# A change to a kernel

A Trainium2 kernel in raw Bass. Each change is traced through the code before it is run; then its result is given, and at the end why.

## The inputs

From the reference program:

~~~python
kernel_name = 'mk_early_fusion_d1_tok_img768_r4_ad33c6'
~~~

The reference program's inputs, by name, type and shape:

~~~text
x: float32 [4, 3, 64, 64]
txt: float32 [4, 128, 192]
L0_tok_W0: float32 [64, 48]
L0_tok_b0: float32 [64]
L0_tok_W1: float32 [64, 192]
L0_tok_b1: float32 [64]
L0_tok_W2: float32 [64, 768]
L0_tok_b2: float32 [64]
L0_tok_Wf: float32 [192, 192]
L0_tok_bf: float32 [192]
L0_tok_idx0: int32 [4096]
L0_tok_idx1: int32 [1024]
L0_tok_idx2: int32 [256]
L0_attn_in_proj_w: float32 [384, 192]
L0_attn_conv_w: float32 [192, 1, 4]
L0_attn_conv_b: float32 [192]
L0_attn_dt_w: float32 [192, 192]
L0_attn_dt_b: float32 [192]
L0_attn_B_w: float32 [16, 192]
L0_attn_C_w: float32 [16, 192]
L0_attn_A_log: float32 [192, 16]
L0_attn_D_param: float32 [192]
L0_attn_out_w: float32 [192, 192]
L0_attn_ln_g: float32 [192]
L0_attn_ln_b: float32 [192]
L0_ffn_Wr: float32 [8, 192]
L0_ffn_Wi: float32 [8, 768, 192]
L0_ffn_bi: float32 [8, 768]
L0_ffn_Wo: float32 [8, 192, 768]
L0_ffn_bo: float32 [8, 192]
~~~

## The kernel

This version passes the check below. Parts that the changes do not touch are left out, as marked.

~~~python
from contextlib import ExitStack
import concourse.bass as bass
import numpy as np
from concourse import mybir
F32 = mybir.dt.float32
BF16 = mybir.dt.bfloat16
I32 = mybir.dt.int32
U32 = mybir.dt.uint32
ALU = mybir.AluOpType
ACT = mybir.ActivationFunctionType
AX_X = mybir.AxisListType.X
P = 128
NB = 4
C = 192
CB = C - P
NJ = 3
L = NJ * P
NT = NJ * NB
EMB = 64
GROUP = 16
# ... lines 21 to 23 left out
S = 16
K = 4
U = 2 * L
E = 8
# ... lines 28 to 34 left out
CHUNK = P + K - 1
# ... lines 36 to 52 left out
C_ROW = C_ID + P
C_NEG = C_ROW + 2 * S
# ... lines 55 to 60 left out
C_LOG = C_EPS + 1
N_CST = C_LOG + len(LOG1P_PAIRS)
# ... lines 63 to 68 left out
H_W, H_CB, H_DTB, H_D, H_A = 0, 4, 5, 6, 7
# ... lines 70 to 73 left out
    for pair in range(2):
        for part in range(3):
# ... lines 76 to 97 left out
def interpolation(n_in, copies):
    pos = np.clip((np.arange(N_IMG) + 0.5) * (n_in / N_IMG) - 0.5, 0, n_in - 1)
    lo = np.floor(pos).astype(int)
    hi = np.minimum(lo + 1, n_in - 1)
# ... lines 102 to 108 left out
def build(nc, d, out):
    with ExitStack() as ctx:
        def sb(name, shape, dt=F32):
            return ctx.enter_context(nc.sbuf_tensor(name, shape, dt))
        def sem(name):
            return ctx.enter_context(nc.semaphore(name))
        cst = sb("cst", [P, N_CST])
# ... lines 116 to 118 left out
        b12 = sb("b12", [P, 1])
        warm_act = sb("warm_act", [P, 1])
        b0 = sb("b0", [EMB, 1])
        ip_a = sb("ip_a", [P, 2 * C])
        ip_b = sb("ip_b", [P, 2 * C])
# ... lines 124 to 126 left out
        wr = sb("wr", [P, 2, E])
        gb_c = sb("gb_c", [P, 2, 2])
        w_rt = sb("w_rt", [P, 2, 2 * E])
        w_b = sb("w_b", [P, 2, E])
        w_two = sb("w_two", [P, 2, 2 * E])
        g_sum = sb("g_sum", [P, E])
        b_sum = sb("b_sum", [P, E])
# ... lines 134 to 146 left out
        xt_a = sb("xt_a", [P, NB * P])
        xt_b = sb("xt_b", [P, 2 * P])
# ... lines 149 to 151 left out
        b_parts = sb("b_parts", [P, 2, L], BF16)
# ... lines 153 to 172 left out
        def early(parts, n):
            nonlocal taken
            taken += n
            assert taken <= (E - LATE) * W_E
            return w_all[0:parts, taken - n:taken]
        g0 = early(P, G0 * 12).rearrange("p (d r) -> p d r", d=G0)
        g1 = early(P, G1 * 48).rearrange("p (d r) -> p d r", d=G1)
# ... lines 180 to 189 stand in the diff
        w2T = early(PATCH[2], GROUP * EMB).rearrange("p (k e) -> p k e", k=GROUP)
        w0T = early(PATCH[0] * GROUP, EMB)
        w1T = early(96, 2 * EMB).rearrange("p (k e) -> p k e", k=2)
        wf_hi = early(P, C)
        wf_lo = early(EMB + 1, C)
        owt_a = early(P, C)
        owt_b = early(CB, C)
        ones_p = early(P, P)
# ... lines 198 to 204 left out
        hcs = [scan_buffer(6 * P) for _ in range(2)]
        c_sb = [scan_buffer(6 * P) for _ in range(RING)]
        squares = [scan_buffer(6 * CHUNK) for _ in LOG1P_PAIRS]
        rest = scan_buffer(2 * CHUNK)
        bc_rows = scan_buffer(2 * CHUNK)
# ... lines 210 to 253 left out
        ps = ctx.enter_context(nc.psum_tensor("ps", [P, 8, 512], F32))
# ... lines 255 to 266 left out
        ld_mix = sem("ld_mix")
        ld_exp = sem("ld_exp")
        gath12 = sem("gath12")
# ... lines 270 to 275 stand in the diff
        patch_sb = sem("patch_sb")
        fine_ps = sem("fine_ps")
        fine_sb = sem("fine_sb")
        fused_ps = sem("fused_ps")
        fused_sb = sem("fused_sb")
# ... lines 281 to 287 left out
        xn_ready = sem("xn_ready")
        xt_ps = sem("xt_ps")
        xt_ready = sem("xt_ready")
        x_ps = sem("x_ps")
        x_out = sem("x_out")
        z_ps = sem("z_ps")
        z_ready = sem("z_ready")
# ... lines 295 to 298 left out
        bc_copied = sem("bc_copied")
        bc_stored = sem("bc_stored")
        split_step = sem("split_step")
        abs_rdy = sem("abs_ready")
        linear_rdy = sem("linear_ready")
# ... lines 304 to 310 left out
        lead_set = sem("lead_set")
# ... lines 312 to 331 left out
        ones_set = sem("ones_set")
        w_sum_ps = sem("w_sum_ps")
        owt_ps = sem("owt_ps")
        owt_rdy = sem("owt_rdy")
        w_rt_step = sem("w_rt_step")
        rows_ps = sem("rows_ps")
        rows_rdy = sem("rows_rdy")
# ... lines 339 to 361 left out
        down_ps = sem("down_ps")
        y_rdy = sem("y_rdy")
        y_sent = sem("y_sent")
# ... lines 365 to 374 stand in the diff
            return at % 6 == 5
        def pool_drives(at):
            return (at + 1) // 6
        def vector_drives(at):
            return at + 1 - pool_drives(at)
        def run_of(t3, n):
            lo, hi = RUNS[n]
            return (t3[:, 0:NB, lo:hi].rearrange("p (b k) n -> p b k n", b=2), t3[:, NB:6, lo:hi])
# ... lines 383 to 390 left out
        def x_high(n):
            return (3, 0) if n < 2 else (5, 256)
        def xt_bank(n):
# ... lines 394 to 399 stand in the diff
            return (0, 1, 2) if jt == 0 else (5, 4, 4)
        def six(b):
            return ps[:, b:b + 2, :].rearrange("p b n -> p (b n)")[:, 256:1024].rearrange("p (q n) -> p q n", q=6)
# ... lines 403 to 439 left out
        def _(sp):
# ... lines 441 to 460 left out
            def store_bc(n):
                sp.wait_ge(bc_copied, n + 1)
                lo, hi = RUNS[n]
# ... lines 464 to 540 left out
        def _(pool):
            pool.wait_ge(ld_idx, 16)
            def gather(dst, table, col, signal):
                pool.indirect_dma_start(dst, None, d[table], bass.IndirectOffsetOnAxis(
                    ap=gidx[:, col:col + 1].bitcast(U32), axis=0)).then_inc(signal, 16)
            for n in range(G2):
                gather(g2[:, n, :], "pix2", G0 + G1 + n, gath12)
# ... lines 548 to 554 stand in the diff
                nc.gpsimd.tensor_tensor(h_tok[:, JS[n], :, :], h_tok[:, JS[n], :, :],
                                        ln_gb[:, 1:2, :].to_broadcast([P, NB, C]), ALU.add).then_inc(hb_rdy, 1)
            def inserted_work(n, s):
                if n == 0:
                    if s == 4:
                        pool.wait_ge(xn_ready, 3)
                    elif s == 7:
                        pool.wait_ge(conv_step, 8 * 3)
                    elif s == 11:
                        pool.wait_ge(split_step, 5 * 3)
# ... lines 565 to 596 left out
            for i in range(MT):
# ... lines 598 to 606 left out
                pool.indirect_dma_start(sum_dram, bass.IndirectOffsetOnAxis(
                    ap=tok_row[:, i:i + 1].bitcast(U32), axis=0), y_out[:, i % 2, :], None,
                    compute_op=ALU.add).then_inc(y_sent, 16)
        @block.tensor
        def _(pe):
            def coarse_transposes():
                pe.wait_ge(rearr, 1)
                for b in range(NB):
                    mm = nc.tensor.transpose(ps[0:96, 0, P * b:P * b + P], r1[:, 96 * b:96 * b + 96], ident)
                mm.then_inc(coarse_ps, 1)
                for n in range(G2):
# ... lines 618 to 653 stand in the diff
                for o, ch in ((ps[:, 5, 0:E], slice(0, P)), (ps[0:CB, 5, E:2 * E], slice(P, C)),
                              (ps[CB:P, 5, E:2 * E], slice(P, C))):
                    nc.tensor.matmul(o, owt_a[:, ch], w_rt[:, 0, E:2 * E], start=True, stop=False)
                    mm = nc.tensor.matmul(o, owt_b[:, ch], w_rt[0:CB, 1, E:2 * E], start=False, stop=True)
                mm.then_inc(mixed_ps, 1)
            def coarse_levels():
                pe.wait_ge(ld_tok, 16 * N_TOK)
                pe.wait_ge(coarse_sb, 3)
                for kh in range(2):
                    nc.tensor.matmul(ps[0:EMB, 0, 0:256], w1T[:, kh, :], t1[:, 256 * kh:256 * kh + 256],
                                     start=(kh == 0), stop=(kh == 1))
                for k in range(GROUP):
                    mm = nc.tensor.matmul(ps[EMB:2 * EMB, 1, 0:64], w2T[:, k, :], t2[:, 64 * k:64 * k + 64],
                                          start=(k == 0), stop=(k == GROUP - 1))
# ... lines 668 to 679 stand in the diff
                pe.wait_ge(rearr, 2 + jt)
                if jt:
                    pe.wait_ge(abs_rdy, 4)
                    pe.wait_ge(linear_rdy, 4)
                for b in range(NB):
                    mm = nc.tensor.transpose(ps[0:48, patch_bank(jt)[0], P * b:P * b + P],
                                             r0[:, 48 * (NB * jt + b):48 * (NB * jt + b) + 48], ident)
                mm.then_inc(patch_ps, 1)
# ... lines 688 to 694 stand in the diff
                pe.wait_ge(coarse_sb, 7)
                if jt == 0:
                    pe.wait_ge(abs_rdy, 2)
                    pe.wait_ge(linear_rdy, 2)
                    pe.wait_ge(bc_copied, 1)
# ... lines 700 to 702 left out
                for h in range(2):
                    nc.tensor.matmul(ps[:, patch_bank(jt)[2] + h, 0:2 * C], i12[:, P * jt:P * jt + P],
                                     z12[:, 2 * C * h:2 * C * h + 2 * C], start=True, stop=False, skip_group_check=True)
            def fused_tokens(jt):
                pe.wait_ge(fine_sb, jt + 1)
                for b in range(NB):
                    mm = nc.tensor.matmul(ps[:, patch_bank(jt)[2] + b // 2, C * (b % 2):C * (b % 2) + C],
# ... lines 710 to 722 stand in the diff
                    for pair in range(2):
                        hb = CB * pair
                        mm = nc.tensor.matmul(ps[hb:hb + CB, b64, P * i:P * i + P], xn[:, j, 2 * pair + i, P:C], ident,
                                              start=True, stop=True)
                mm.then_inc(xt_ps, 1)
# ... lines 728 to 747 stand in the diff
                if n == 1:
                    pe.wait_ge(abs_rdy, 2)
                    pe.wait_ge(linear_rdy, 2)
                low_done, done = project(0, n, [ps[:, 4 + pair, 0:256] for pair in range(2)], *x_high(n))
                low_done.then_inc(x_ps, 1)
# ... lines 753 to 755 left out
            def u_rows(pair, n):
                hb, t = 64 * pair, slice(*RUNS[n])
# ... lines 758 to 760 left out
            def dt_low(n):
# ... lines 762 to 766 left out
                for pair in range(2):
                    hb = 64 * pair
                    mm = nc.tensor.matmul(o[pair], dw[hb:hb + 64, 1, 0:P], u_rows(pair, n)[1],
                                          start=False, stop=True, skip_group_check=True)
                mm.then_inc(dt_ps, 1)
            def dt_high_and_bc(n):
                bank = (3, 2) if n < 2 else (4, 5)
                if n == 1:
                    pe.wait_ge(fused_sb, 1)
                if n == 2:
# ... lines 777 to 783 stand in the diff
                                         start=True, stop=False, skip_group_check=True)
                    for pair in range(2):
                        hb = 64 * pair
                        mm = nc.tensor.matmul(two(ps[hb:hb + 64, bank[k], 0:2 * width(n)]), w[k][1][hb:hb + 64],
                                              u_rows(pair, n)[1], start=False, stop=True, skip_group_check=True)
                    mm.then_inc(dt_ps if k == 0 else bc_ps, 1)
            def keep_warm(n, bank):
                for _ in range(n):
                    nc.tensor.matmul(ps[:, bank, 0:256], ident, cst[:, 0:256], start=True, stop=True)
            pe.wait_ge(ld_cst, 16)
            keep_warm(WARM["input weights"], 0)
            norm_transposes(0)
# ... lines 796 to 812 stand in the diff
            keep_warm(1, 7)
# ... lines 814 to 820 stand in the diff
            pe.wait_ge(x_out, 4)
            dt_low(1)
# ... lines 823 to 828 stand in the diff
                if by_pool(at):
                    return
                if at >= 2:
# ... lines 832 to 834 left out
                if s == 0:
                    pe.wait_ge(split_step, 5 * min(n + 2, 3))
                o, b = inner(wide(p)), chunk(b_parts, n)
# ... lines 838 to 841 left out
            def skip_term(n):
                if n == 0:
                    pe.wait_ge(diag_rdy, 1)
                    pe.wait_ge(z_ready, 2)
# ... lines 846 to 881 left out
            def out_projection(j, i):
# ... lines 883 to 887 left out
                for b in (i, 2 + i):
                    hb = 64 * (b // 2)
# ... lines 890 to 902 left out
            for at in range(STEPS):
                n, s = at // S, at % S
                spread_b(at)
                if n == 0:
                    if s == 1:
                        filler(4)
                        fine_level(1)
                    elif s == 2:
# ... lines 911 to 916 stand in the diff
                        x_projection(2)
                    elif s == 8:
                        pe.wait_ge(x_out, 6)
                        token_rows(2, 4, 0)
                        z_projection(2, 4)
                    elif s == 10:
                        pe.wait_ge(z_ready, 3)
# ... lines 924 to 1041 left out
        def _(act):
            def coarse_order():
                act.wait_ge(gath12, 16 * (G2 + G1))
                nc.scalar.activation(r1.rearrange("p (b d c) -> p d b c", b=NB, d=G1),
                                     g1.rearrange("p d (b c) -> p d b c", b=NB), ACT.Copy).then_inc(rearr, 1)
            def load_table(func):
                nc.scalar.activation(warm_act[:, :], cst[:, C_EPS:C_EPS + 1], func)
            def coarse_transposed():
                act.wait_ge(coarse_ps, 1)
                nc.scalar.activation(t1.rearrange("p (k b t) -> p b k t", k=2, b=NB),
                                     ps[0:96, 0, :].rearrange("p (b k t) -> p b k t", b=NB, k=2), ACT.Copy)\
                    .then_inc(coarse_sb, 1)
                act.wait_ge(coarse_ps, 2)
                for n in range(G2):
                    nc.scalar.activation(t2[:, 512 * n:512 * n + 512].rearrange("p (k b t) -> p b k t", k=8, b=NB),
                                         ps[0:48, 1 + n, :].rearrange("p (b k t) -> p b k t", b=NB, k=8), ACT.Copy)\
                        .then_inc(coarse_sb, 1)
# ... lines 1059 to 1066 stand in the diff
                    nc.scalar.activation(z12[:, 2 * C * h:2 * C * h + 2 * C], ps[0:80, 6 + h, 0:2 * C], ACT.Copy)\
# ... lines 1068 to 1093 stand in the diff
                    ACT.Copy).then_inc(rearr, 1)
            def patches_transposed(jt):
                act.wait_ge(patch_ps, jt + 1)
                nc.scalar.activation(t0[:, 512 * jt:512 * jt + 512], ps[0:48, patch_bank(jt)[0], :], ACT.Copy).then_inc(patch_sb, 1)
            def fine_level(jt):
                act.wait_ge(fine_ps, jt + 1)
                if jt:
                    act.wait_ge(fused_ps, jt)
                nc.scalar.activation(ycat_lo[0:EMB, :], ps[0:EMB, patch_bank(jt)[1], :], ACT.Identity,
                                     bias=b0[:, 0:1]).then_inc(fine_sb, 1)
            def fused_tokens(jt):
                act.wait_ge(fused_ps, jt + 1)
                o = patch_bank(jt)[2]
                if jt == 0:
# ... lines 1108 to 1110 left out
                    nc.scalar.activation(h_tok[:, jt, 0:2, :].rearrange("p b c -> p (b c)"), ps[:, o, 0:2 * C], ACT.Copy)\
                        .then_inc(fused_sb, 1)
                    return
                nc.scalar.activation(h_tok[:, jt, :, :].rearrange("p (h b) c -> p h (b c)", h=2), ps[:, o:o + 2, 0:2 * C],
                                     ACT.Copy).then_inc(fused_sb, 1)
            def deviation(n):
                norm, j = NORMS[n]
                act.wait_ge(mean_rdy, n + 1)
                t = slice(NB * j, NB * j + NB)
                nc.scalar.activation(std[:, norm, t], mv[:, norm, t, 1], ACT.Sqrt, bias=cst[:, C_EPS:C_EPS + 1])\
# ... lines 1121 to 1131 stand in the diff
                b, at = x_high(n)
                act.wait_ge(x_ps, 2 * n + (2 if n == 2 else 1))
                nc.scalar.activation(x3[:, 0:NB, t].rearrange("p (b k) n -> p b k n", b=2),
                                     ps[:, 4:6, 0:256].rearrange("p b (k n) -> p b k n", k=2), ACT.Copy).then_inc(x_out, 1)
                act.wait_ge(x_ps, 2 * n + 2)
                nc.scalar.activation(x3[:, NB:6, t], ps[:, b, at:at + 256].rearrange("p (k n) -> p k n", k=2),
                                     ACT.Copy).then_inc(x_out, 1)
            def gate_of(n, bank):
                act.wait_ge(z_ps, n + 1)
                nc.scalar.activation(chunk(z3, JS[n]), six(bank), ACT.Silu).then_inc(z_ready, 1)
            def convolved_part(n, g):
                act.wait_ge(conv_step, 8 * n + K * (g + 1))
                nc.scalar.activation(run_of(u3, n)[g], run_of(y3, n)[g], ACT.Silu,
                                     bias=chan[:, g, H_CB:H_CB + 1]).then_inc(u_ready, 1)
# ... lines 1146 to 1148 left out
            def absolute(n, g):
                act.wait_ge(dt_ps, 2 * n + g + 1)
                nc.scalar.activation(run_of(dt3, n)[g], dt_bank(n)[g], ACT.Abs,
                                     bias=chan[:, g, H_DTB:H_DTB + 1]).then_inc(abs_rdy, 1)
            def linear(n, g):
                nc.scalar.activation(run_of(dtu3, n)[g], dt_bank(n)[g], ACT.Relu,
                                     bias=chan[:, g, H_DTB:H_DTB + 1]).then_inc(linear_rdy, 1)
            def b_and_c_rows(n):
                act.wait_ge(bc_ps, n + 1)
                if n:
                    act.wait_ge(split_step, 5 * n)
                    act.wait_ge(bc_stored, 32 * n)
                nc.scalar.activation(bc_rows[:, 0:2 * width(n)], bc_bank(n), ACT.Copy).then_inc(bc_copied, 1)
            def exponential(n):
                act.wait_ge(abs_rdy, 2 * n + 2)
                e = dt3[:, :, RUNS[n][0]:RUNS[n][1]]
                nc.scalar.activation(e, e, ACT.Exp, scale=-1.0).then_inc(exp_rdy, 1)
            def squares_of(n, start=0, stop=len(LOG1P_PAIRS)):
                act.wait_ge(exp_rdy, n + 1)
                if n:
                    act.wait_ge(log_step, 4 * n)
                for i in range(start, stop):
                    nc.scalar.activation(packed(squares[i], n, 6), dt3[:, :, RUNS[n][0]:RUNS[n][1]], ACT.Square,
                                         bias=cst[:, C_LOG + i:C_LOG + i + 1]).then_inc(square_rdy, 1)
            act.wait_ge(ld_cst, 16)
            load_table(ACT.Sqrt)
# ... lines 1175 to 1202 stand in the diff
            deviation(1)
            transposed(1)
            load_table(ACT.Silu)
            x_of(1)
            convolved_part(1, 0)
            gate_of(1, 6)
# ... lines 1209 to 1219 stand in the diff
                n, s = at // S, at % S
                if s == 0 or s == 1:
                    act.wait_ge(dt_rdy, min(n + 2, 3))
                if by_pool(at):
                    act.wait_ge(scanned, at - 1)
                    o = inner(wide(at % 2))
                    if n:
                        lead = segments(wide(at % 2))
                        nc.scalar.activation(lead[:, :, 1:2], lead[:, :, 0:1], ACT.Copy)
# ... lines 1229 to 1252 left out
            def router_rows(j):
                act.wait_ge(shift_rdy, j + 1)
                for t in range(NB * j, NB * j + NB):
                    ins = nc.scalar.activation(xf[:, t, 0:C], h_tok[:, j, t - NB * j, :], ACT.Identity,
                                               bias=shift[:, t:t + 1], scale=rstd[:, 2, t:t + 1])
                ins.then_inc(xf_rdy, 1)
# ... lines 1259 to 1262 left out
            for at in range(STEPS):
# ... lines 1264 to 1272 left out
                if n == 0:
                    if s == 0:
                        fine_level(1)
                    elif s == 3:
# ... lines 1277 to 1283 stand in the diff
                    elif s == 8:
                        act.wait_ge(z_ps, 3)
                        token_rows(2, 4, 0)
# ... lines 1287 to 1321 left out
            def hidden(i, p):
# ... lines 1323 to 1325 left out
                for f in range(FC):
                    ins = nc.scalar.activation(hid[p][:, P * f:P * f + P],
                                               ps[:, 2 + 2 * p + f // 3, P * (f % 3):P * (f % 3) + P],
                                               ACT.Gelu, bias=w_now[p][:, W_BI + f:W_BI + f + 1])
                ins.then_inc(hid_rdy, 1)
            hidden(0, 0)
            def expert_tile(i, q):
# ... lines 1333 to 1339 left out
                nc.scalar.activation(y_out[:, p, :], ps[:, 6 + p, 0:C], ACT.Copy,
                                     scale=gate_q[:, q:q + 1]).then_inc(y_rdy, 1)
            expert_loop(act, expert_tile)
        @block.vector
# ... lines 1344 to 1349 stand in the diff
            def scan_constants():
                rows = cst[:, C_ROW:C_ROW + 2 * S].rearrange("p (u s) -> p u s", u=2)
                v.tensor_copy(pick[:, 0:2, :, :].rearrange("p u s c -> p (u s) c"),
                              cst[:, C_ROW:C_ROW + 2 * S].rearrange("p (n o) -> p n o", o=1)
                              .to_broadcast([P, 2 * S, P])).then_inc(dve_set, 1)
                for half in range(2):
                    v.tensor_copy(pick[:, 2, :, 64 * half:64 * half + 64],
                                  rows[:, half, :].rearrange("p (s o) -> p s o", o=1).to_broadcast([P, S, 64]))\
                        .then_inc(dve_set, 1)
                v.memset(ones_e[:, :], 1.0).then_inc(dve_set, 1)
                for r in range(RING):
                    ins = v.memset(segments(decay[:, r, :])[:, :, 0:2], 0.0)
                ins.then_inc(dve_set, 1)
            groups = 0
            inverses = 0
            def means(src, first=0):
                nonlocal groups
                norm, j = NORMS[groups]
                for b in range(first, NB):
                    ins = v.bn_stats(stats[:, b, :], src[b])
                ins.then_inc(ln_step, 1)
                groups += 1
                dve.wait_ge(ln_step, groups - groups // (3 + 2 * NJ - 1))
                for b in range(NB):
                    ins = v.bn_aggr(mv[:, norm, NB * j + b, :], stats[:, b, :])
                ins.then_inc(mean_rdy, 1)
# ... lines 1376 to 1384 left out
            def normalise(norm, dst, src, t):
                return v.tensor_scalar(dst, src, mv[:, norm, t, 0:1], rstd[:, norm, t:t + 1], ALU.subtract, ALU.mult)
            def router_weights():
                def wide_e(a):
# ... lines 1389 to 1395 stand in the diff
                v.tensor_tensor(w_rt[:, :, E:2 * E], w_rt[:, :, 0:E], wide_e(gb_c[:, :, 0]), ALU.mult).then_inc(w_rt_step, 1)
                v.tensor_tensor(w_b[:, :, :], w_rt[:, :, 0:E], wide_e(gb_c[:, :, 1]), ALU.mult).then_inc(w_rt_step, 1)
                v.memset(w_two[:, :, :], 0.0).then_inc(w_rt_step, 1)
                dve.wait_ge(w_rt_step, 4)
                for half in range(2):
                    rows = slice(CB * half, CB * half + CB)
                    v.tensor_copy(w_two[rows, half, :], w_rt[rows, 1, :]).then_inc(w_rt_step, 1)
            def input_scores():
                dve.wait_ge(rows_rdy, NJ)
                v.tensor_tensor(p1[:, :, :], p1[:, :, :], std[:, 0, :].rearrange("p (t o) -> p t o", o=1)
                                .to_broadcast([P, NT, E]), ALU.mult).then_inc(p1_step, 1)
                dve.wait_ge(p1_step, 1)
                v.tensor_tensor(p1[:, :, :], p1[:, :, :], b_sum[:, :].rearrange("p (o e) -> p o e", o=1)
                                .to_broadcast([P, NT, E]), ALU.add).then_inc(p1_step, 1)
            def input_means(n):
                if n == 1:
                    dve.wait_ge(fused_ps, 1)
                    o = patch_bank(0)[2]
                    rows = [ps[:, o + b // 2, C * (b % 2):C * (b % 2) + C] for b in range(NB)]
                    for b in range(2):
                        ins = v.bn_stats(stats[:, b, :], rows[b])
                    ins.then_inc(low_stats, 1)
# ... lines 1418 to 1422 left out
                else:
                    dve.wait_ge(fused_sb, n)
                means([h_tok[:, JS[n], b, :] for b in range(NB)])
            def input_norm(n):
                j = JS[n]
# ... lines 1428 to 1433 stand in the diff
                v.tensor_scalar(run_of(dtu3, n)[g], dt_bank(n)[g], chan[:, g, H_DTB:H_DTB + 1], 0.0,
                                ALU.add, ALU.max).then_inc(linear_rdy, 1)
            def convolution(n):
                lo, hi = RUNS[n]
                for g, q in ((0, slice(0, NB)), (1, slice(NB, 6))):
                    at = 8 * n + K * g
                    dve.wait_ge(x_out, 2 * n + g + 1)
                    y = y3[:, q, lo:hi]
                    v.tensor_scalar(y, x3[:, q, lo + K - 1:hi + K - 1], chan[:, g, H_W + K - 1:H_W + K], None,
                                    ALU.mult).then_inc(conv_step, 1)
                    for k in range(K - 1):
                        dve.wait_ge(conv_step, at + k + 1)
                        v.scalar_tensor_tensor(y, x3[:, q, lo + k:hi + k], chan[:, g, H_W + k:H_W + k + 1], y,
                                               ALU.mult, ALU.add).then_inc(conv_step, 1)
            def split(n):
                lo, hi = RUNS[n]
                part = b_parts[:, :, lo:hi]
                rows, low = packed(bc_rows, n, 2), packed(rest, n, 2)
                dve.wait_ge(bc_copied, n + 1)
                v.tensor_copy(part, rows).then_inc(split_step, 1)
                dve.wait_ge(split_step, 5 * n + 1)
                v.scalar_tensor_tensor(low, part, cst[:, C_NEG:C_NEG + 1], rows, ALU.mult, ALU.add).then_inc(split_step, 1)
                dve.wait_ge(split_step, 5 * n + 2)
                v.tensor_copy(part, low).then_inc(split_step, 1)
                dve.wait_ge(split_step, 5 * n + 3)
                v.scalar_tensor_tensor(low, part, cst[:, C_NEG + 1:C_NEG + 2], low, ALU.mult, ALU.add)\
                    .then_inc(split_step, 1)
                dve.wait_ge(split_step, 5 * n + 4)
                v.tensor_copy(part, low).then_inc(split_step, 1)
            def softplus(n):
                lo, hi = RUNS[n]
# ... lines 1465 to 1472 left out
                dve.wait_ge(linear_rdy, 2 * n + 2)
                v.scalar_tensor_tensor(e, poly, LOG1P_SCALE, dtu, ALU.mult, ALU.add).then_inc(dt_rdy, 1)
                dve.wait_ge(dt_rdy, n + 1)
                v.tensor_tensor(dtu, e, u3[:, :, lo:hi], ALU.mult).then_inc(dtu_rdy, 1)
# ... lines 1477 to 1485 left out
            split(0)
            softplus(0)
            dve.wait_ge(a_exp, 1)
            v.tensor_scalar(a_neg[:, :, :], a_neg[:, :, :], -1.0, None, ALU.mult).then_inc(a_exp, 1)
            input_means(1)
            dve.wait_ge(fused_sb, 1)
            input_norm(1)
            dve.wait_ge(xt_ps, 4)
# ... lines 1494 to 1500 stand in the diff
            v.memset(segments(wide(1))[:, :, 0:2], 0.0).then_inc(lead_set, 1)
            softplus(1)
            def state_step(at):
                n, p = at // S, at % 2
                if at % S == 0:
                    dve.wait_ge(dtu_rdy, min(n + 2, 3))
# ... lines 1507 to 1511 left out
                else:
                    dve.wait_ge(b_wide, vector_drives(at))
                    v.tensor_tensor(inner(wide(p)), chunk(dtu3, n), inner(wide(p)), ALU.mult).then_inc(driven, 1)
# ... lines 1515 to 1521 left out
                v.tensor_tensor_scan(states[p], fade, drive, 0.0, ALU.mult, ALU.add).then_inc(scanned, 1)
# ... lines 1523 to 1535 left out
            def residual(j):
                dve.wait_ge(attn_ps, j + 1)
                means([attn_rows(j, b)[:, 0:C] for b in range(NB)])
                for b in range(NB):
                    ins = normed_rows(j, b)
# ... lines 1541 to 1554 left out
            def new_h(j):
                for b in range(NB):
                    t = NB * j + b
                    ins = v.scalar_tensor_tensor(h_tok[:, j, b, :], rr(b), rstd[:, 1, t:t + 1], h_tok[:, j, b, :],
# ... lines 1559 to 1567 left out
            def largest(j):
                for t in range(NB * j, NB * j + NB):
                    ins = v.max(top_v[:, t, :], logit[:, t, :])
                ins.then_inc(top_step, 1)
                dve.wait_ge(top_step, 2 * j + 1)
            def its_experts(j):
                for t in range(NB * j, NB * j + NB):
                    ins = v.max_index(top_i[:, t, :], top_v[:, t, :], logit[:, t, :])
# ... lines 1576 to 1620 left out
            for b in (0, 2):
                ins = v.bn_stats(stats[:, b, :], attn_rows(2, b)[:, 0:C])
# ... lines 1623 to 1820 left out
~~~

## The check

Each version is built for the chip and then run in the instruction-level simulator with its race detector on. The run must end, and the outputs must be finite and agree with the reference within bounds. A version can fail by a data race, a semaphore race, a deadlock, NaN or inf, wrong values, a read of memory that it has not written, or a refusal by the build. The simulator fills memory that was never written with NaN and refuses most reads of bytes that still belong to an earlier tile. The race detector takes semaphore waits and drains, with what follows from them, as order. Queue order serves between TensorE's matmuls and transposes, except in the row-tile case below; on another engine it does not order a compute instruction's write after an earlier compute instruction's read, whatever the distance. It also counts as data races, when nothing orders them, two engines on one PSUM bank and 32-partition quadrant, reads included; two matmuls from different row tiles of one tiling mode into one bank and quadrant; and two Pool instructions in which different Q7 cores both read or both write the same 16 partitions, the cores being counted from each operand's start partition. A wait on an engine's compute instruction covers its earlier compute instructions. Most reads of SBUF or PSUM bytes last written under another tensor's name are refused, padding included.

## Change 1, to the kernel above

~~~diff
--- before.py
+++ after.py
@@ -180,10 +180,12 @@
         g2 = early(P, G2 * 192).rearrange("p (d r) -> p d r", d=G2)
         r0 = early(P, 384)
         r1 = early(P, 384)
+        xt0_a = early(P, NB * P)
+        xt0_b = early(P, 2 * P)
         t0 = early(48, 1024)
         t1 = early(96, 512)
         t2 = early(48, 1024)
-        y12t = early(P, NB * 64)
+        y12t = early(P, NB * 80).rearrange("p (b t) -> p b t", b=NB)
         i12 = early(80, N_IMG)
         z12 = early(80, NB * C)
         ycat_lo = early(EMB + 1, NB * P)
@@ -270,6 +272,9 @@
         gath0 = [sem("gath0_0"), sem("gath0_1")]
         dve_set = sem("dve_set")
         rearr = sem("rearr")
+        gath_most = sem("gath_most")
+        rest_step = sem("rest_step")
+        half_normed = sem("half_normed")
         coarse_ps = sem("coarse_ps")
         coarse_sb = sem("coarse_sb")
         patch_ps = sem("patch_ps")
@@ -365,10 +370,11 @@
         sum_set = sem("sum_set")
         out_st = sem("out_st")
         N_TOK, N_IN, N_MIX = 11, 3, 12
+        MOST = GROUP - 2
         JS = [2, 0, 1]
         RUNS = [(2 * P + K - 1, L), (0, P), (P, 2 * P + K - 1)]
         NORMS = [(0, 2), (0, 0), (0, 1), (1, 0), (2, 0), (1, 1), (2, 1), (1, 2), (2, 2)]
-        WARM = {"input weights": 10, "coarse levels": 2, "fine patches": 2, "patches": 7, "normed rows": 7, "convolution": 2,
+        WARM = {"input weights": 10, "coarse levels": 2, "interpolated": 5, "most patches": 3, "normed rows": 7, "convolution": 1,
                 "first step": 10, "last rows": 11, "slots": 20, "bias rows": 1, "first tile": 4}
         STEPS = NJ * S
         def by_pool(at):
@@ -394,6 +400,8 @@
             return (7, 6) if n < 2 else (4, 5)
         def bc_bank(n):
             return ps[:, 2 if n < 2 else 5, 0:2 * width(n)]
+        def normed_t(n):
+            return (xt0_a, xt0_b) if n == 0 else (xt_a, xt_b)
         def packed(t, n, a):
             return t[:, 0:a * width(n)].rearrange("p (a n) -> p a n", a=a)
         def patch_bank(jt):
@@ -548,7 +556,26 @@
             for n in range(G1):
                 gather(g1[:, n, :], "pix1", G0 + n, gath12)
             for n in range(G0):
-                gather(g0[:, n, :], "pix0", n, gath0[n // GROUP])
+                gather(g0[:, n, :], "pix0", n, gath_most if n < MOST else gath0[n // GROUP])
+            def split(n):
+                lo, hi = RUNS[n]
+                part = b_parts[:, :, lo:hi]
+                rows, low, other = (packed(t, n, 2) for t in (bc_rows, rest, hcs[1]))
+                pool.wait_ge(bc_copied, n + 1)
+                nc.gpsimd.tensor_copy(part, rows).then_inc(split_step, 1)
+                pool.wait_ge(split_step, 5 * n + 1)
+                nc.gpsimd.tensor_scalar(low, part, cst[:, C_NEG:C_NEG + 1], None, ALU.mult).then_inc(rest_step, 1)
+                pool.wait_ge(rest_step, 1)
+                nc.gpsimd.tensor_tensor(low, low, rows, ALU.add).then_inc(split_step, 1)
+                pool.wait_ge(split_step, 5 * n + 2)
+                nc.gpsimd.tensor_copy(part, low).then_inc(split_step, 1)
+                pool.wait_ge(split_step, 5 * n + 3)
+                nc.gpsimd.tensor_scalar(other, part, cst[:, C_NEG + 1:C_NEG + 2], None, ALU.mult).then_inc(rest_step, 1)
+                pool.wait_ge(rest_step, 2)
+                nc.gpsimd.tensor_tensor(low, low, other, ALU.add).then_inc(split_step, 1)
+                pool.wait_ge(split_step, 5 * n + 4)
+                nc.gpsimd.tensor_copy(part, low).then_inc(split_step, 1)
+            split(1)
             pool.wait_ge(ld_mix, 16 * N_MIX)
             def add_shift(n):
                 pool.wait_ge(xn_ready, n + 1)
@@ -618,36 +645,36 @@
                     for b in range(NB):
                         mm = nc.tensor.transpose(ps[0:48, 1 + n, P * b:P * b + P], g2[:, n, 48 * b:48 * b + 48], ident)
                 mm.then_inc(coarse_ps, 1)
-            def router_weights():
+            def router_sums():
                 pe.wait_ge(ld_mix, 16 * N_MIX)
                 pe.wait_ge(ones_set, 1)
-                pe.wait_ge(z_ready, 1)
-                nc.tensor.matmul(ps[:, 6, 0:E], ones_p, wr[:, 0, :], start=True, stop=False)
-                nc.tensor.matmul(ps[:, 6, 0:E], ones_p[0:CB, :], wr[0:CB, 1, :], start=False, stop=True)\
+                pe.wait_ge(x_out, 2)
+                nc.tensor.matmul(ps[:, 5, 0:E], ones_p, wr[:, 0, :], start=True, stop=False)
+                nc.tensor.matmul(ps[:, 5, 0:E], ones_p[0:CB, :], wr[0:CB, 1, :], start=False, stop=True)\
                     .then_inc(w_sum_ps, 1)
+            def out_weights_transposed():
+                pe.wait_ge(fused_sb, 2)
                 for at, c in ((0, slice(0, P)), (256, slice(P, C))):
-                    o = ps[0:c.stop - c.start, 7, at:at + C]
+                    o = ps[0:c.stop - c.start, 5, at:at + C]
                     nc.tensor.matmul(o[:, 0:P], ow[:, 0, c], ident, start=True, stop=True)
                     mm = nc.tensor.matmul(o[:, P:C], ow[0:CB, 1, c], ident[0:CB, 0:CB], start=True, stop=True)
                 mm.then_inc(owt_ps, 1)
+            def weight_sums():
+                for at, lo, hi in ((128, w_rt[:, 0, E:2 * E], w_rt[0:CB, 1, E:2 * E]),
+                                   (128 + E, w_b[:, 0, :], w_b[0:CB, 1, :])):
+                    nc.tensor.matmul(ps[:, 4, at:at + E], ones_p, lo, start=True, stop=False)
+                    nc.tensor.matmul(ps[:, 4, at:at + E], ones_p[0:CB, :], hi, start=False, stop=True)
             def token_rows(n, bank, at):
+                low, high = normed_t(n)
                 for i in range(2):
                     o = ps[:, bank, at + 4 * E * i:at + 4 * E * i + 4 * E]
                     for half in range(2):
                         b = 2 * half + i
-                        nc.tensor.matmul(o[:, 2 * E * half:2 * E * half + 2 * E], xt_a[:, P * b:P * b + P], w_rt[:, 0, :],
+                        nc.tensor.matmul(o[:, 2 * E * half:2 * E * half + 2 * E], low[:, P * b:P * b + P], w_rt[:, 0, :],
                                          start=(half == 0), stop=False, skip_group_check=True)
-                    mm = nc.tensor.matmul(o, xt_b[:, P * i:P * i + P], w_two[:, :, :].rearrange("p h e -> p (h e)"),
+                    mm = nc.tensor.matmul(o, high[:, P * i:P * i + P], w_two[:, :, :].rearrange("p h e -> p (h e)"),
                                           start=False, stop=True, skip_group_check=True)
                 mm.then_inc(rows_ps, 1)
-            def first_rows():
-                pe.wait_ge(w_rt_step, 6)
-                pe.wait_ge(abs_rdy, 1)
-                pe.wait_ge(linear_rdy, 1)
-                for at, lo, hi in ((0, w_rt[:, 0, E:2 * E], w_rt[0:CB, 1, E:2 * E]), (E, w_b[:, 0, :], w_b[0:CB, 1, :])):
-                    nc.tensor.matmul(ps[:, 5, at:at + E], ones_p, lo, start=True, stop=False)
-                    nc.tensor.matmul(ps[:, 5, at:at + E], ones_p[0:CB, :], hi, start=False, stop=True)
-                token_rows(0, 5, 64)
             def mixed_weights():
                 attn_free(0)
                 pe.wait_ge(owt_rdy, 1)
@@ -668,12 +695,10 @@
                 mm.then_inc(coarse_ps, 1)
             def coarse_rows():
                 pe.wait_ge(coarse_sb, 5)
-                pe.wait_ge(w_rt_step, 1)
-                pe.wait_ge(owt_rdy, 1)
+                pe.wait_ge(ones_set, 1)
+                pe.wait_ge(z_ready, 1)
                 for b in range(NB):
-                    o = ps[:, 6 + b // 2, C * (b % 2):C * (b % 2) + C]
-                    nc.tensor.matmul(o[0:64, :], y12t[0:64, 64 * b:64 * b + 64], wf_hi[0:64, :], start=True, stop=True)
-                    mm = nc.tensor.matmul(o[64:80, :], y12t[64:128, 16 * b:16 * b + 16], wf_hi[64:128, :],
+                    mm = nc.tensor.matmul(ps[0:80, 6 + b // 2, C * (b % 2):C * (b % 2) + C], y12t[:, b, :], wf_hi,
                                           start=True, stop=True)
                 mm.then_inc(coarse_ps, 1)
             def patch_transposes(jt):
@@ -688,7 +713,7 @@
             def fine_level(jt):
                 pe.wait_ge(patch_sb, jt + 1)
                 if jt:
-                    pe.wait_ge(rows_rdy, 2)
+                    pe.wait_ge(rows_rdy, 1)
                 nc.tensor.matmul(ps[0:EMB, patch_bank(jt)[1], :], w0T, t0[:, 512 * jt:512 * jt + 512],
                                  start=True, stop=True).then_inc(fine_ps, 1)
             def interpolated(jt):
@@ -710,13 +735,16 @@
                                           ycat_lo[:, P * b:P * b + P], wf_lo, start=False, stop=True, skip_group_check=True)
                 mm.then_inc(fused_ps, 1)
             def norm_transposes(n):
-                pe.wait_ge(xn_ready, n + 1)
+                pe.wait_ge(half_normed, n + 1)
                 j, (a, b64) = JS[n], xt_bank(n)
                 if n == 1:
                     pe.wait_ge(coarse_sb, 7)
                 if n == 2:
-                    pe.wait_ge(fused_sb, 2)
+                    pe.wait_ge(owt_rdy, 1)
+                    pe.wait_ge(rows_rdy, 2)
                 for b in range(NB):
+                    if b == 2:
+                        pe.wait_ge(xn_ready, n + 1)
                     mm = nc.tensor.transpose(ps[:, a, P * b:P * b + P], xn[:, j, b, 0:P], ident)
                 mm.then_inc(xt_ps, 1)
                 for i in range(2):
@@ -728,20 +756,21 @@
             def project(xz, n, out_low, high_bank, at):
                 pe.wait_ge(xt_ready, 2 * n + 2)
                 low, high = slice(C * xz, C * xz + P), slice(C * xz + P, C * xz + C)
+                x_a, x_b = normed_t(n)
                 out_high = [ps[CB * pair:CB * pair + CB, high_bank, at:at + 256] for pair in range(2)]
                 for pair in range(2):
-                    nc.tensor.matmul(out_low[pair], ip_a[:, low], xt_a[:, 256 * pair:256 * pair + 256],
+                    nc.tensor.matmul(out_low[pair], ip_a[:, low], x_a[:, 256 * pair:256 * pair + 256],
                                      start=True, stop=False, skip_group_check=True)
                 for pair in range(2):
                     hb = CB * pair
-                    low_done = nc.tensor.matmul(out_low[pair], ip_b[hb:hb + CB, low], xt_b[hb:hb + CB, :],
+                    low_done = nc.tensor.matmul(out_low[pair], ip_b[hb:hb + CB, low], x_b[hb:hb + CB, :],
                                                 start=False, stop=True, skip_group_check=True)
                 for pair in range(2):
-                    nc.tensor.matmul(out_high[pair], ip_a[:, high], xt_a[:, 256 * pair:256 * pair + 256],
+                    nc.tensor.matmul(out_high[pair], ip_a[:, high], x_a[:, 256 * pair:256 * pair + 256],
                                      start=at == 0, stop=False, skip_group_check=True)
                 for pair in range(2):
                     hb = CB * pair
-                    mm = nc.tensor.matmul(out_high[pair], ip_b[hb:hb + CB, high], xt_b[hb:hb + CB, :],
+                    mm = nc.tensor.matmul(out_high[pair], ip_b[hb:hb + CB, high], x_b[hb:hb + CB, :],
                                           start=False, stop=True, skip_group_check=True)
                 return low_done, mm
             def x_projection(n):
@@ -777,7 +806,7 @@
                     pe.wait_ge(abs_rdy, 5)
                     pe.wait_ge(linear_rdy, 5)
                 w = ((dw[:, 0, P:C], dw[:, 1, P:C]), (bc[:, 0, :], bc[:, 1, :]))
-                for k in (1, 0):
+                for k in (0, 1) if n == 1 else (1, 0):
                     for pair in range(2):
                         hb = 64 * pair
                         nc.tensor.matmul(two(ps[hb:hb + 64, bank[k], 0:2 * width(n)]), w[k][0], u_rows(pair, n)[0],
@@ -796,17 +825,18 @@
             pe.wait_ge(ld_in, 16 * N_IN)
             x_projection(0)
             z_projection(0, 6)
+            router_sums()
             coarse_transposes()
-            router_weights()
+            keep_warm(WARM["coarse levels"], 3)
             coarse_levels()
-            pe.wait_ge(x_out, 2)
+            pe.wait_ge(w_rt_step, 1)
             dt_low(0)
             dt_high_and_bc(0)
             coarse_rows()
-            keep_warm(WARM["fine patches"], 0)
-            first_rows()
             interpolated(0)
-            keep_warm(WARM["patches"], 7)
+            keep_warm(WARM["interpolated"], 7)
+            pe.wait_ge(gath_most, 16 * MOST)
+            keep_warm(WARM["most patches"], 7)
             patch_transposes(0)
             keep_warm(1, 7)
             fine_level(0)
@@ -814,7 +844,6 @@
             fused_tokens(0)
             keep_warm(WARM["normed rows"], 0)
             norm_transposes(1)
-            pe.wait_ge(rows_rdy, 1)
             x_projection(1)
             z_projection(1, 6)
             keep_warm(WARM["convolution"], 0)
@@ -823,6 +852,7 @@
             dt_high_and_bc(1)
             pe.wait_ge(abs_rdy, 3)
             pe.wait_ge(linear_rdy, 3)
+            weight_sums()
             token_rows(1, 4, 0)
             def spread_b(at):
                 n, s, p = at // S, at % S, at % 2
@@ -911,6 +941,10 @@
                         interpolated(1)
                     elif s == 3:
                         fused_tokens(1)
+                    elif s == 4:
+                        out_weights_transposed()
+                    elif s == 5:
+                        token_rows(0, 4, 64)
                     elif s == 6:
                         norm_transposes(2)
                     elif s == 7:
@@ -1059,8 +1093,8 @@
             def coarse_levels():
                 act.wait_ge(ld_tok, 16 * N_TOK)
                 act.wait_ge(coarse_ps, 3)
-                nc.scalar.activation(y12t[0:64, :], ps[0:EMB, 0, 0:256], ACT.Identity, bias=b12[0:64, 0:1]).then_inc(coarse_sb, 1)
-                nc.scalar.activation(y12t[64:128, 0:64], ps[EMB:2 * EMB, 1, 0:64], ACT.Identity, bias=b12[64:128, 0:1]).then_inc(coarse_sb, 1)
+                nc.scalar.activation(y12t[0:64, :, 0:64], ps[0:EMB, 0, 0:256].rearrange("p (b t) -> p b t", b=NB), ACT.Identity, bias=b12[0:64, 0:1]).then_inc(coarse_sb, 1)
+                nc.scalar.activation(y12t[64:128, :, 64:80], ps[EMB:2 * EMB, 1, 0:64].rearrange("p (b t) -> p b t", b=NB), ACT.Identity, bias=b12[64:128, 0:1]).then_inc(coarse_sb, 1)
             def coarse_rows():
                 act.wait_ge(coarse_ps, 4)
                 for h in range(2):
@@ -1068,26 +1102,27 @@
                         .then_inc(coarse_sb, 1)
             def out_weights_transposed():
                 act.wait_ge(owt_ps, 1)
-                nc.scalar.activation(owt_a, ps[:, 7, 0:C], ACT.Copy)
-                nc.scalar.activation(owt_b, ps[0:CB, 7, 256:256 + C], ACT.Copy).then_inc(owt_rdy, 1)
+                nc.scalar.activation(owt_a, ps[:, 5, 0:C], ACT.Copy)
+                nc.scalar.activation(owt_b, ps[0:CB, 5, 256:256 + C], ACT.Copy).then_inc(owt_rdy, 1)
             def token_rows(n, bank, at):
-                act.wait_ge(rows_ps, n + 1)
+                act.wait_ge(rows_ps, (2, 1, 3)[n])
                 o = ps[:, bank, at:at + 2 * E * NB].rearrange("p (i h e) -> p h i e", i=2, h=2)
                 nc.scalar.activation(p1[:, NB * JS[n]:NB * JS[n] + NB, :].rearrange("p (h i) e -> p h i e", h=2),
                                      o[:, :, :, 0:E], ACT.Copy)
                 nc.scalar.activation(xn[:, JS[n], :, C:C + E].rearrange("p (h i) e -> p h i e", h=2), o[:, :, :, E:2 * E],
                                      ACT.Copy).then_inc(rows_rdy, 1)
-            def first_rows():
+            def weight_sums():
                 act.wait_ge(rows_ps, 1)
-                nc.scalar.activation(g_sum[:, :], ps[:, 5, 0:E], ACT.Copy, scale=-1.0)
-                nc.scalar.activation(b_sum[:, :], ps[:, 5, E:2 * E], ACT.Copy)
-                token_rows(0, 5, 64)
+                nc.scalar.activation(g_sum[:, :], ps[:, 4, 128:128 + E], ACT.Copy, scale=-1.0)
+                nc.scalar.activation(b_sum[:, :], ps[:, 4, 128 + E:128 + 2 * E], ACT.Copy)
             def mixed_weights():
                 act.wait_ge(mixed_ps, 1)
                 nc.scalar.activation(ow[:, :, C:C + E], ps[:, 5, 0:2 * E].rearrange("p (k e) -> p k e", k=2), ACT.Copy)\
                     .then_inc(mixed_rdy, 1)
             def patch_order(jt):
-                act.wait_ge(gath0[jt], 16 * GROUP)
+                if jt == 0:
+                    act.wait_ge(gath_most, 16 * MOST)
+                act.wait_ge(gath0[jt], 16 * (GROUP - MOST if jt == 0 else GROUP))
                 nc.scalar.activation(
                     r0[:, 192 * jt:192 * jt + 192].rearrange("p (b k c) -> p k b c", b=NB, k=GROUP),
                     g0[:, GROUP * jt:GROUP * jt + GROUP, :].rearrange("p k (b c) -> p k b c", b=NB),
@@ -1121,11 +1156,12 @@
                     .then_inc(std_rdy, 1)
             def transposed(n):
                 a, b64 = xt_bank(n)
+                low, high = normed_t(n)
                 act.wait_ge(xt_ps, 2 * n + 1)
-                nc.scalar.activation(xt_a[:, :], ps[:, a, :], ACT.Copy).then_inc(xt_ready, 1)
+                nc.scalar.activation(low[:, :], ps[:, a, :], ACT.Copy).then_inc(xt_ready, 1)
                 if n != 1:
                     act.wait_ge(xt_ps, 2 * n + 2)
-                    nc.scalar.activation(xt_b[:, :], ps[:, b64, 0:2 * P], ACT.Copy).then_inc(xt_ready, 1)
+                    nc.scalar.activation(high[:, :], ps[:, b64, 0:2 * P], ACT.Copy).then_inc(xt_ready, 1)
             def x_of(n):
                 j = JS[n]
                 t = slice(K - 1 + P * j, K - 1 + P * j + P)
@@ -1175,28 +1211,25 @@
             deviation(0)
             transposed(0)
             x_of(0)
+            load_table(ACT.Silu)
             coarse_order()
             gate_of(0, 6)
             coarse_transposed()
             act.wait_ge(ld_tok, 16 * N_TOK)
             convolved(0)
-            out_weights_transposed()
             coarse_levels()
             absolute(0, 0)
             absolute(0, 1)
             b_and_c_rows(0)
+            coarse_rows()
             exponential(0)
             nc.scalar.activation(a_neg[:, :, :], chan[:, :, H_A:H_A + S], ACT.Exp).then_inc(a_exp, 1)
-            squares_of(0, 0, 1)
-            coarse_rows()
-            squares_of(0, 1, 3)
-            first_rows()
-            patch_order(0)
-            squares_of(0, 3, 4)
-            patches_transposed(0)
+            squares_of(0)
             for g in range(2):
                 ins = nc.scalar.activation(diag[:, g, :], ident, ACT.Copy, scale=chan[:, g, H_D:H_D + 1])
             ins.then_inc(diag_rdy, 1)
+            patch_order(0)
+            patches_transposed(0)
             fine_level(0)
             load_table(ACT.Sqrt)
             fused_tokens(0)
@@ -1209,11 +1242,12 @@
             convolved_part(1, 1)
             load_table(ACT.Exp)
             absolute(1, 0)
-            b_and_c_rows(1)
             absolute(1, 1)
             exponential(1)
+            b_and_c_rows(1)
             squares_of(1)
             patch_order(1)
+            weight_sums()
             token_rows(1, 4, 0)
             act.wait_ge(a_exp, 2)
             def decay_of(at):
@@ -1277,7 +1311,9 @@
                         fused_tokens(1)
                     elif s == 4:
                         deviation(2)
+                        out_weights_transposed()
                     elif s == 5:
+                        token_rows(0, 4, 64)
                         transposed(2)
                     elif s == 6:
                         x_of(2)
@@ -1344,6 +1380,8 @@
         def _(dve):
             v = nc.vector
             dve.wait_ge(ld_cst, 16)
+            v.memset(y12t[0:64, :, 64:80], 0.0)
+            v.memset(y12t[64:128, :, 0:64], 0.0)
             v.memset(ones_p, 1.0).then_inc(ones_set, 1)
             v.memset(ycat_lo[EMB:EMB + 1, :], 1.0).then_inc(dve_set, 1)
             v.memset(x3[:, :, 0:K - 1], 0.0).then_inc(dve_set, 1)
@@ -1389,7 +1427,7 @@
                     return a.rearrange("p (k o) -> p k o", o=1).to_broadcast([P, 2, E])
                 dve.wait_ge(ld_mix, 16 * N_MIX)
                 dve.wait_ge(w_sum_ps, 1)
-                v.scalar_tensor_tensor(w_rt[:, :, 0:E], ps[:, 6, 0:E].rearrange("p (o e) -> p o e", o=1)
+                v.scalar_tensor_tensor(w_rt[:, :, 0:E], ps[:, 5, 0:E].rearrange("p (o e) -> p o e", o=1)
                                        .to_broadcast([P, 2, E]), -1.0 / C, wr[:, :, :], ALU.mult, ALU.add)\
                     .then_inc(w_rt_step, 1)
                 dve.wait_ge(w_rt_step, 1)
@@ -1428,6 +1466,8 @@
                 inverse()
                 for b in range(NB):
                     ins = normalise(0, xn[:, j, b, 0:C], h_tok[:, j, b, :], NB * j + b)
+                    if b == 1:
+                        ins.then_inc(half_normed, 1)
                 ins.then_inc(xn_ready, 1)
             def linear(n, g):
                 dve.wait_ge(abs_rdy, 2 * n + g + 1)
@@ -1494,7 +1534,6 @@
             v.tensor_copy(xt_b[:, :], ps[:, xt_bank(1)[1], 0:2 * P]).then_inc(xt_ready, 1)
             convolution(1)
             linear(1, 0)
-            split(1)
             linear(1, 1)
             v.memset(segments(wide(0))[:, :, 0:2], 0.0)
             dve.wait_ge(linear_rdy, 4)
~~~

### Trace

1. The hunks in order.
- Buffers: `xt0_a` (512 columns) and `xt0_b` (256) join `early`; `y12t` grows from 256 to 320.
- Semaphores: `gath_most`, `rest_step`, `half_normed`.
- Constants: `MOST = 14`, new `WARM` keys; `normed_t(n)`.
- Pool: the first 14 pix0 gathers signal `gath_most`; `split(1)` moves from DVE to Pool, with `hcs[1]` as scratch.
- PE: `router_sums` uses bank 5. `out_weights_transposed` uses bank 5 at s=4, `weight_sums` bank 4 columns 128:144, `token_rows(0,4,64)` runs at s=5. `coarse_rows` becomes one matmul per b. `norm_transposes` is split by `half_normed`, and dt comes before bc for n=1.
- ACT: matching moves; `rows_ps` thresholds are (2,1,3).
- DVE: two memsets of `y12t`, `w_rt` read from bank 5, `half_normed`, `split(1)` removed.

2. Space. Growth is 512+256+64 = 832 columns against `assert taken <= (E - LATE) * W_E`. `LATE` and `W_E` are left out, so the total cannot be formed.

3. `y12t`. Does each of the 128 contraction rows hold finite data in 80 columns? Partitions 0:64 get ACT data in 0:64 and zeros in 64:80; partitions 64:128 get zeros in 0:64 and data in 64:80. All four rectangles are disjoint and cover the tile. PE waits `coarse_sb, 5` for ACT and `ones_set, 1`, whose memset follows both zero memsets on DVE. The zeros cancel the unwanted half of `wf_hi`, so output rows 0:64 and 64:80 match the former pair.

4. Banks 6 and 7 in `coarse_rows`. The waits on `w_rt_step` and `owt_rdy` are gone, but the w sum and the transposed weights no longer live there. Remaining former readers: `transposed(0)` (passed by `xt_ready` in `project`) and `gate_of(0, 6)`, closed by `pe.wait_ge(z_ready, 1)`.

5. Bank 5 early. `x_of(0)` reads 4:6, and `router_sums` waits `x_out, 2`. DVE then reads bank 5 and gives `w_rt_step` 1, which PE awaits before `dt_low(0)`. Could that hang? DVE's `linear(0, .)` needs `abs_rdy`, hence `dt_low(0)`. A hang follows only if `router_weights()` is called after `linear(0, .)`. Those calls are in the omitted lines before `split(0)`, so the order is not printed; `w_sum_ps` itself is supplied before the PE wait.

6. `keep_warm(..., 3)`: bank 3 held x high, read by `x_out` 2, already waited. `keep_warm(WARM["interpolated"], 7)`: ACT's read of bank 7 ended at `coarse_sb` 7, awaited in `interpolated(0)`. Both are clean.

7. `first_rows` waited `w_rt_step, 6`, and that wait is gone. Who orders `w_rt`, `w_b` and `w_two` now? PE waits `linear_rdy, 3` before `weight_sums()`. The third increment is DVE's `linear(1, 0)`. Router weights must precede it unless the run hangs, as it needs `abs_rdy` 3, hence `dt_low(1)`, which PE issues behind its wait for `w_rt_step` 1. A wait on an engine's compute instruction covers its earlier compute instructions, so all six steps are done.

8. Bank 4 at that point. dt n=1 low was read by ACT (`abs_rdy` 3) and DVE (`linear_rdy` 3). Two sum groups finish at columns 128:136 and 136:144; `token_rows(1,4,0)` uses 0:64. Its start flags clear bits, not data, as the Trainium skill's PSUM page states, so the sums survive. ACT waits `rows_ps, 1`, reads the sums, then the rows. `fine_level(1)` awaits `rows_rdy, 1`, which covers both reads.

9. Rows order. `rows_ps` is 1 for n=1, 2 for n=0, 3 for n=2; ACT waits (2,1,3)[n] agree. At s=4 PE waits `fused_sb, 2`, freeing banks 4 and 5, then writes bank 5. At s=5 rows go to bank 4 columns 64:128. `norm_transposes(2)` at s=6 waits `owt_rdy, 1` and `rows_rdy, 2`, closing both banks. ACT's `deviation(2)` before the copy needs DVE means, which wait for `fused_sb` 2; no cycle.

10. `xt0_a`/`xt0_b` are written by ACT for n=0 (both branches, since n != 1), and read at x/z projection and again at s=5. The later read keeps them live longer inside `w_all`. Expert loads could overwrite them; their waits are in the omitted SP lines. `owt_a`, another early buffer, is read still later by `mixed_weights`, which shows some early bytes live beyond s=5, but does not prove it for this slot.

11. `x_projection(1)` lost `rows_rdy, 1`. That guarded bank 5 rows, no longer there; `abs_rdy`/`linear_rdy` 2 guard banks 4:6. Bank 3's fused data was read before `half_normed` 2, since DVE `input_norm(1)` follows `fused_sb, 1` and its own bank reads. `half_normed` covers b=0,1; `xn_ready` covers 2,3.

12. Pool `split(1)`. `bc_copied` 2 follows ACT's wait on `split_step, 5`, so Pool's counts 6..10 do not mix with DVE's. Each same-engine dependency has a wait: 6, rest 1, 7, 8, rest 2, 9. `low` is rewritten after copy 8; the final copy into `part` follows the `other` read through rest 2 and 9. Shapes are [P,2,128], all from partition 0, all SBUF. Pool's product then add gives the same residual as the fused form. `cst` is ordered through ACT's `ld_cst`.

13. `hcs[1]` reuse: a product at step 1 depends on a scan that follows `b_wide`, and PE's `spread_b` waits `split_step` 10 at s=0. The Pool read ended at 9. `rest` for run 2: `bc_copied` 3 follows `split_step, 10`. Did PE lose DVE order by Pool's taking over? `linear_rdy` 3, the DVE operation just before the old split, is already awaited.

14. Does Pool's early block starve anything? `bc_copied` 2 needs PE, ACT, DVE and SP's `bc_stored` 32; the printed chain never needs `hb_rdy`. Pool's gathers all precede it. ACT's `exponential(1)` moved ahead waits only its own `abs_rdy` 4, supplied by dt-first order on PE.

15. Gather counts: 14×16 = 224 on `gath_most`, 2×16 = 32 on `gath0[0]`, 256 on `gath0[1]`; the waits match and each is the full count.

16. Weighing: no printed line breaks an order, count or shape. The riskiest new access is the weight read in step 7, closed by `pe.wait_ge(linear_rdy, 3)`. The unseen expert loads over `xt0_a` and the unseen place of `router_weights()` remain as doubt. The forecast is a pass.

Verdict before the run: it passes the check (chance of passing: 76 in 100).

### Result

The version failed with a data race.

~~~text
PsumBankConflict: PSUM bank conflict (core 0): DVE WRITE(ps) and the earlier Activation READ(ps) both use PSUM bank 2, partitions 0-31, and nothing orders them: the earlier instruction is Activation instruction #48 and engine DVE is only synchronized with Activation instructions through #46.
Prior Instruction I-2311 : ACT Activation wait:S[bc_stored]>=32 out=[dt.float32@w_all_set+18054:[[18496, 128], [1, 256]]] in=[dt.float32@ps_set+1024:[[4096, 128], [1, 256]], 0, 1, 0] func=ActivationFunctionType.Copy  update:S[bc_copied]++1
Current Instruction I-3031 : DVE Memset wait:S[linear_ready]>=4 out=[dt.float32@ps_set+1146:[[4096, 128], [130, 6], [1, 2]]] mode=Const constant=0  update:S[lead_set]++1
~~~

## Trying a fix

The earlier instruction is ACT's `b_and_c_rows(1)`: it waits `bc_stored` 32, reads 256 columns from element 1024, bank 2, and increments `bc_copied`. The current one is DVE's `wide(1)` memset, which increments `lead_set`; its six pieces start at element 1146, so it too touches bank 2. Its only wait there, `linear_rdy` 4, covers ACT through #46; the copy is #48, behind `exponential(1)`. Formerly DVE's `split(1)` waited `bc_copied` 2 before this memset. Removing `split(1)` from DVE removed that order; moving `b_and_c_rows(1)` behind `absolute(1, 1)` removed the cover from `abs_rdy` 4. DVE must again wait `bc_copied` 2 before this memset. Putting the wait there keeps the new split and ACT order. `wide(0)` was not named; PE's spread already waits `split_step` 10.

~~~diff
--- before.py
+++ after.py
@@ -1538,4 +1538,5 @@
             v.memset(segments(wide(0))[:, :, 0:2], 0.0)
             dve.wait_ge(linear_rdy, 4)
+            dve.wait_ge(bc_copied, 2)
             v.memset(segments(wide(1))[:, :, 0:2], 0.0).then_inc(lead_set, 1)
             softplus(1)
~~~

`bc_copied` reaches 2 when ACT's copy completes, so its bank 2 read precedes the memset. The wait adds no cycle: the copy needs PE's `bc_ps` 2, DVE's earlier `split_step` 5 and SP's `bc_stored` 32, none behind this memset. No count or space changes. What remains is a later fault hidden by this stop, likely in the lifetime of `xt0_a` against expert loads or in bank 4 and 5 traffic during the scan. Chance of passing: 77 in 100.

The patched version passed the check.

The run confirms that one wait ended the reported conflict and that the check found no fault left; the patched version was not run on a chip. The SP lines that give `bc_stored` 32 are left out, so that the wait adds no cycle rests on the run, which ended. The patch cures the fault and keeps the change whole: the split stays on Pool, ACT keeps its new order, and DVE waits for ACT's copy before the `wide(1)` memset. "DVE must again wait `bc_copied` 2" is too strong: a wait for `split_step` 6, which Pool gives behind that count, would order the memset too.

## Why change 1 failed

The deciding rule is in the check and in the Trainium skill's PSUM page: two engines may not use one PSUM bank and quadrant without order, reads included.

Before the change, DVE's own wait for `bc_copied` 2 protected the memset, and ACT's program order covered the copy a second time.

A second pair was exposed with it. `for k in (0, 1) if n == 1` makes PE write the bc rows after the dt matmuls that lead to `linear_rdy` 4, so that write was unordered with the memset too. No run reported it. The copy itself waited `bc_ps` 2, so the patch's wait orders both pairs.

A chip is exposed to real harm: a collision, zeroed B or C columns before the copy, or cleared lead columns overwritten by PE.

The trace in hindsight. No step visited the memset `v.memset(segments(wide(1))[:, :, 0:2], 0.0)`, which follows the place of the removed `split(1)` on DVE. Step 13 asked only whether PE lost DVE order. Step 14 took the move of `exponential(1)` and the dt-first order as a question of supply alone. The waits that left DVE with `split(1)`, `bc_copied` 2 above all, were never checked against DVE's next accesses. Step 16's "no printed line breaks an order" was therefore false.

The code gave enough to raise the doubt. `bc_bank` puts run 1 in bank 2. `wide` is defined in omitted lines, but the loop's other printed work uses banks 4 and up, so the two wide buffers likely lie in banks 0 to 3. Following `linear_rdy` 4 back gives `abs_rdy` 4, then `dt_ps` 4, and neither covers the bc matmuls or the ACT copy once both are issued later. The counts in steps 12, 13 and 15 hold.

To carry over. When a block moves to another engine, list each wait it took along and check it against the old engine's next accesses, PSUM banks included. If the same change reorders the producer, follow the remaining semaphore back to see which instructions it still covers.
